# A change to a kernel

A Trainium2 kernel in Tile for eight cores. Each change is traced through the code before it is run; then its result is given, and at the end why.

## The reference

~~~python
import numpy as np
import jax
import jax.numpy as jnp
def _softmax(x, axis=-1):
    return jax.nn.softmax(x, axis=axis)
def _gelu(x):
    return jax.nn.gelu(x, approximate=True)
def _silu(x):
    return jax.nn.silu(x)
def _sigmoid(x):
    return jax.nn.sigmoid(x)
def _layernorm(x, axis=-1, eps=1e-05):
    m = jnp.mean(x, axis=axis, keepdims=True)
    v = jnp.var(x, axis=axis, keepdims=True)
    return (x - m) / jnp.sqrt(v + eps)
def _scatter_add(tgt, idx, src, axis=0):
    return tgt.at[idx].add(src)
def _segment_sum(src, seg, n):
    return jax.ops.segment_sum(src, seg, n)
kernel_name = 'mk_flamingo_gated_d1_seqx_r2_99710b'
def setup_float32(seed: int=0):
    np.random.seed(seed)
    _w = jnp.asarray
    def _rec_inputs():
        import jax
        import jax.numpy as jnp
        _rk = jax.random.key(0)
        x = -0.000125 + 0.9999 * jax.random.normal(jax.random.fold_in(_rk, 1), (4, 2048, 512), jnp.float32)
        _lenS = 2048 - jax.random.randint(jax.random.fold_in(_rk, 7), (4,), 0, max(1, 2048 // 4) + 1, jnp.int32)
        _lenS2 = 77 - jax.random.randint(jax.random.fold_in(_rk, 8), (4,), 0, max(1, 77 // 4) + 1, jnp.int32)
        _ctx_1024P = jax.random.normal(jax.random.fold_in(_rk, 11), (4, 16, 512), jnp.float32)
        _ctx_1024c = jax.random.dirichlet(jax.random.fold_in(_rk, 511), 0.3 * jnp.ones((16,), jnp.float32), (4, 77))
        _ctx_1024t = jnp.einsum('bsk,bkd->bsd', _ctx_1024c, _ctx_1024P)
        _ctx_1024t = _ctx_1024t * jax.lax.rsqrt(jnp.mean(jnp.square(_ctx_1024t)) + 1e-12) * 0.953939
        ctx_1024 = 4.13588e-05 + 0.999923 * (_ctx_1024t + 0.3 * jax.random.normal(jax.random.fold_in(_rk, 611), (4, 77, 512), jnp.float32))
        _g = jax.random.normal(jax.random.fold_in(_rk, 9001), (2, 1), jnp.float32)
        _g = jnp.sign(_g) * jnp.maximum(jnp.abs(_g), 1.0) + (_g == 0) * 1.0
        g_xattn = _g[0]
        g_ffn = _g[1]
        return (x, ctx_1024, g_xattn, g_ffn)
    x, ctx_1024, g_xattn, g_ffn = _rec_inputs()
    def _L0_xattn_setup():
        import jax, jax.numpy as jnp
        import numpy as np
        key = jax.random.key(0)
        k1, k2 = jax.random.split(key)
        hidden_states = jax.random.normal(k1, (8, 2048, 512), dtype=jnp.float32)
        visual_hidden_state = jax.random.normal(k2, (8, 512, 512), dtype=jnp.float32)
        return {'hidden_states': hidden_states, 'visual_hidden_state': visual_hidden_state}
    _L0_xattn_all = _L0_xattn_setup()
    _L0_xattn_in = {k: v for k, v in _L0_xattn_all.items() if k in ()}
    del _L0_xattn_all
    def _L0_ffn_setup():
        import jax, jax.numpy as jnp
        import numpy as np
        ALPHA = 1.0
        key = jax.random.key(0)
        ks = jax.random.split(key, 7)
        B, S, IN, OUT = (8, 4096, 512, 512)
        RANK, DDIM, UDIM = (4, 100, 50)
        return {'hidden_states': jax.random.normal(ks[0], (B, S, IN), dtype=jnp.float32), 'W': jax.random.normal(ks[1], (OUT, IN), dtype=jnp.float32) * 0.02, 'b': jax.random.normal(ks[2], (OUT,), dtype=jnp.float32) * 0.02, 'lora_down': jax.random.normal(ks[3], (RANK, DDIM), dtype=jnp.float32) * 0.1, 'lora_up': jax.random.normal(ks[4], (UDIM, RANK), dtype=jnp.float32) * 0.1, 'down_aux': jax.random.normal(ks[5], (DDIM, IN), dtype=jnp.float32) * 0.03, 'up_aux': jax.random.normal(ks[6], (OUT, UDIM), dtype=jnp.float32) * 0.03}
    _L0_ffn_all = _L0_ffn_setup()
    _L0_ffn_in = {k: v for k, v in _L0_ffn_all.items() if k in ('W', 'b', 'lora_down', 'lora_up', 'down_aux', 'up_aux')}
    del _L0_ffn_all
    return {'x': x, 'ctx_1024': ctx_1024, 'g_xattn': g_xattn, 'g_ffn': g_ffn, 'L0_ffn_W': _L0_ffn_in['W'], 'L0_ffn_b': _L0_ffn_in['b'], 'L0_ffn_lora_down': _L0_ffn_in['lora_down'], 'L0_ffn_lora_up': _L0_ffn_in['lora_up'], 'L0_ffn_down_aux': _L0_ffn_in['down_aux'], 'L0_ffn_up_aux': _L0_ffn_in['up_aux']}
def reference_float32(x, ctx_1024, g_xattn, g_ffn, L0_ffn_W, L0_ffn_b, L0_ffn_lora_down, L0_ffn_lora_up, L0_ffn_down_aux, L0_ffn_up_aux):
    import jax
    import jax.numpy as jnp
    def _L0_xattn_ref(hidden_states, visual_hidden_state):
        import jax, jax.numpy as jnp
        import numpy as np
        fusion_scores = jnp.einsum('bsd,bvd->bsv', hidden_states, visual_hidden_state)
        fusion_probs = jax.nn.softmax(fusion_scores, axis=-1)
        fusion_output = jnp.einsum('bsv,bvd->bsd', fusion_probs, visual_hidden_state)
        return fusion_output
    def _L0_ffn_ref(hidden_states, W, b, lora_down, lora_up, down_aux, up_aux):
        import jax, jax.numpy as jnp
        import numpy as np
        ALPHA = 1.0
        lilora_weight = up_aux @ (lora_up @ (lora_down @ down_aux))
        base = jnp.einsum('bsi,oi->bso', hidden_states, W) + b
        delta = jnp.einsum('bsi,oi->bso', hidden_states, lilora_weight)
        return base + ALPHA * delta
    x = x + jnp.tanh(g_xattn[0]) * _L0_xattn_ref(_layernorm(x, axis=-1), ctx_1024)
    x = x + jnp.tanh(g_ffn[0]) * _L0_ffn_ref(_layernorm(x, axis=-1), L0_ffn_W, L0_ffn_b, L0_ffn_lora_down, L0_ffn_lora_up, L0_ffn_down_aux, L0_ffn_up_aux)
    return x
_drawn_inputs = setup_float32
def setup_float32(seed=0):
    import zlib
    import numpy as np
    out = dict(_drawn_inputs(seed))
    spreads = {}
    factors = {'L0_ffn_b': 4.324,
     'L0_ffn_lora_down': 3.111,
     'L0_ffn_lora_up': 3.38,
     'L0_ffn_down_aux': 3.202,
     'L0_ffn_up_aux': 3.347}
    for name, (base, spread) in spreads.items():
        noise = np.random.default_rng([zlib.crc32(name.encode()), seed]).standard_normal(out[name].shape)
        drawn = base * np.exp(spread * noise) if base else spread * noise
        out[name] = jnp.asarray(drawn.astype(out[name].dtype))
    for name, factor in factors.items():
        out[name] = (out[name] * factor).astype(out[name].dtype)
    return out
def setup_inputs():
    return {k: jnp.asarray(v).astype(jnp.bfloat16) for k, v in setup_float32(0).items()}
def reference(**inputs):
    out = reference_float32(**{k: v.astype(jnp.float32) for k, v in inputs.items()})
    return jax.tree.map(lambda v: v.astype(jnp.bfloat16), out)
~~~

## The kernel

This version passes the check below.

~~~python
from concourse import bass, mybir
from concourse.libnrt import PhysicalAddress, get_dma_mask_from_physical, logical_to_physical_core_id
AF = mybir.ActivationFunctionType
ALU = mybir.AluOpType
BF = mybir.dt.bfloat16
F32 = mybir.dt.float32
ET = mybir.EngineType
R, T, P, D, V = 8, 8, 128, 512, 77
VE = V + 2
EPS = 1e-5
ARMS = 128
UP = 72
def input_shard_spec():
    return {
        "x": (("core_a", "core_b"), "hbm", None),
        "ctx_1024": (("core_a", "core_b"), None, None),
    }
def kernel(tc, ins, outs):
    nc = tc.nc
    with (
        tc.sbuf_pool(name="const", bufs=1) as cp,
        tc.sbuf_pool(name="work", bufs=3) as wp,
        tc.psum_pool(name="ps", bufs=1) as pp,
        tc.manual_schedule(engines={ET.PE, ET.DVE, ET.Activation, ET.SP, ET.Pool}),
        nc.allow_non_contiguous_dma(reason="50x4 factor read transposed"),
    ):
        body(nc, tc, cp, wp, pp, ins, outs)
class Planner:
    HOP = {ET.PE: 0.21, ET.Activation: 0.20, ET.DVE: 0.20, ET.Pool: 0.2}
    OWN = {ET.PE: 0.0, ET.Activation: 0.14, ET.DVE: 0.12, ET.Pool: 0.1}
    def __init__(self):
        self.ops, self.writer, self.readers = [], {}, {}
    def load(self, buf, at):
        self.ops.append(dict(eng=None, dur=0.0, fn=None, deps=set(), at=at, due=None))
        self.writer[buf] = len(self.ops) - 1
        self.readers[buf] = []
    def either(self, ac, dv, fn, r=(), w=()):
        i = len(self.ops)
        on_dve = i in ON_DVE
        self.add(ET.DVE if on_dve else ET.Activation, dv if on_dve else ac, lambda: fn(on_dve), r=r, w=w)
        self.ops[i]["alt"] = {ET.Activation: ac, ET.DVE: dv}
    def add(self, eng, dur, fn, r=(), w=(), due=None, at=0.0):
        i, deps = len(self.ops), set()
        for b in r:
            if b in self.writer:
                deps.add(self.writer[b])
        for b in w:
            if b in self.writer:
                deps.add(self.writer[b])
            deps.update(self.readers.get(b, ()))
        deps.discard(i)
        self.ops.append(dict(eng=eng, dur=dur, fn=fn, deps=deps, at=at, due=due))
        for b in r:
            self.readers.setdefault(b, []).append(i)
        for b in w:
            self.writer[b], self.readers[b] = i, []
    def hop(self, a, b):
        if a["eng"] is None:
            return 0.0
        return self.OWN[b["eng"]] if a["eng"] == b["eng"] else self.HOP[b["eng"]]
    def emit(self, order, filler):
        if not order:
            order = [i for i, o in enumerate(self.ops) if o["eng"] is not None]
        for i in order:
            filler() if i < 0 else self.ops[i]["fn"]()
ON_DVE = {37, 50, 69, 70, 88, 114, 127, 166, 267}
ORDER = [
    20, -1, -1, -1, -1, -1, -1, -1, -1, -1, -1, -1, -1, -1, -1, -1, -1, -1, -1, -1, -1, 36, 21, 22, 30, 37, 31,
    -1, -1, 23, 38, 34, 25, 24, 26, 51, 39, 27, 35, 40, 28, 32, 29, 41, 43, 42, 57, 33, 44, 63, 54, 45, 64, 87,
    89, 46, 52, 58, 88, 55, 53, 60, 47, 90, 61, 48, 56, 113, 141, 75, 49, 62, 71, 91, 50, 72, 115, 65, 59, 76, 94,
    80, 77, 92, 116, 66, 95, 81, 93, 142, 102, 117, 118, 143, 96, 82, 69, 144, 97, 167, 83, 73, 84, 98, 74, 168,
    99, 78, 119, 114, 170, 67, 145, 100, 85, 171, 68, 101, 120, 169, 139, 70, 104, 129, 121, 107, 140, 79, 122,
    103, 108, 86, 105, 123, 146, 109, 219, 106, 111, 128, 124, 147, 110, 125, 148, 112, 149, 126, 165, 127, 155,
    150, 166, 130, 131, 133, 132, 151, 137, 191, 134, 220, 152, 221, 172, 135, 193, 153, 181, 136, 192, 157, 138,
    156, 222, 154, 163, 173, 194, 159, 223, 195, 196, 174, 160, 198, 245, 175, 158, 180, 197, 199, 161, 246, 176,
    200, 247, 162, 177, 248, 201, 164, 178, 217, 249, 179, 207, 202, 218, 203, 182, 183, 185, 184, 186, 204, 189,
    243, 224, 187, 205, 233, 225, 188, 244, 208, 226, 209, 190, 227, 206, 211, 215, 228, 212, 229, 213, 250, 230,
    214, 210, 251, 231, 259, 252, 235, 216, 253, 234, 232, 241, 237, 254, 238, 255, 239, 236, 240, 256, 258, 257,
    242, 260, 261, 263, 262, 264, 267, 265, 266, 268,
]
def body(nc, tc, sp, wp, pp, ins, outs):
    x = ins["x"].rearrange("b s d -> (b s) d").rearrange("(p t) d -> p t d", p=P)
    ctx = ins["ctx_1024"].rearrange("b s d -> (b s) d")
    out = outs[0].rearrange("b s d -> (b s) d").rearrange("(r p t) d -> p r t d", r=R, p=P)
    W = ins["L0_ffn_W"].rearrange("(c p) i -> p c i", p=P)
    upa = ins["L0_ffn_up_aux"].rearrange("(c p) u -> p c u", p=P)
    def sb(shape, dt, name):
        return sp.tile(shape, dt, name=name)
    every = sb([P, T, R, D], BF, "every")
    x_sb = [sb([P, n, D], BF, f"x_sb{i}") for i, n in enumerate((1, 1, 2, 4))]
    y_sb = [sb([P, D], BF, f"y{t}") for t in range(T)]
    W_sb = [sb([P, D], BF, f"w{c}") for c in range(4)]
    C = sb([VE, D], BF, "C")
    Cc = sb([V, D], BF, "Cc")
    ident = sb([P, P], BF, "ident")
    gx = sb([P, 2], BF, "gx")
    ld = sb([4, 100], BF, "ld")
    luT = sb([4, UP], BF, "luT")
    da = sb([100, D], BF, "da")
    ua = sb([P, 4, UP], BF, "ua")
    warm = sb([P, 256], BF, "warm")
    def xt(t):
        k, o = ((0, 0), (1, 0), (2, 0), (2, 1), (3, 0), (3, 1), (3, 2), (3, 3))[t]
        return x_sb[k][:, o]
    nc.scalar.preload_act_table_set("natural_log_exp_and_others")
    nc.vector.memset(luT[:, 50:UP], 0.0)
    nc.vector.memset(ua[:, :, 50:UP], 0.0)
    nc.vector.memset(ident[:], 1.0)
    nc.vector.memset(warm[:], 0.0)
    nc.vector.memset(C[64:VE, :], 0.0)
    nc.sync.dma_start(out=Cc[:], in_=ctx)
    nc.sync.dma_start(out=x_sb[0][:], in_=x[:, 0:1])
    nc.sync.dma_start(out=ld[:], in_=ins["L0_ffn_lora_down"][:, :])
    nc.sync.dma_start(out=da[:], in_=ins["L0_ffn_down_aux"][:, :])
    nc.sync.dma_start(out=ua[:, :, 0:50], in_=upa)
    for c in range(4):
        nc.sync.dma_start(out=W_sb[c][:], in_=W[:, c])
    nc.sync.dma_start(out=x_sb[1][:], in_=x[:, 1:2])
    nc.sync.dma_start(out=C[0:V, :], in_=ctx)
    nc.sync.dma_start(out=C[V + 1 : V + 2, :], in_=ins["L0_ffn_b"][:].unsqueeze(0))
    nc.sync.dma_start(out=x_sb[2][:], in_=x[:, 2:4])
    nc.sync.dma_start(out=x_sb[3][:], in_=x[:, 4:8])
    nc.gpsimd.dma_start(out=luT[:, 0:50], in_=ins["L0_ffn_lora_up"][:, :].rearrange("u r -> r u"))
    nc.gpsimd.dma_start(out=gx[:, 0:1], in_=ins["g_xattn"][:].unsqueeze(0).to_broadcast([P, 1]))
    nc.gpsimd.dma_start(out=gx[:, 1:2], in_=ins["g_ffn"][:].unsqueeze(0).to_broadcast([P, 1]))
    nc.gpsimd.affine_select(out=ident[:], in_=ident[:], pattern=[[-1, P]], compare_op=ALU.is_equal,
                            fill=0.0, base=0, channel_multiplier=1)
    eps = sb([P, 1], F32, "eps")
    nc.vector.memset(eps[:], EPS)
    cT = sb([P, 4, VE], BF, "cT")
    nc.vector.memset(cT[:, :, V : V + 1], 1.0)
    nc.vector.memset(cT[:, :, V + 1 : VE], 0.0)
    pl = Planner()
    for buf, at in (("Cc", 2.25), ("x0", 2.8), ("ld", 2.85), ("da", 3.5), ("ua", 3.85), ("w0", 4.35), ("w1", 4.75),
                    ("w2", 5.15), ("w3", 5.55), ("x1", 5.95), ("C", 6.25), ("x2", 7.2), ("x3", 7.2), ("x4", 8.8),
                    ("x5", 8.8), ("x6", 8.8), ("x7", 8.8), ("luT", 2.95), ("gx", 4.0), ("ident", 2.6)):
        pl.load(buf, at)
    bank = [pp.tile([P, D], F32, name=f"bank{k}") for k in range(8)]
    tp = bank[6][:].bitcast(BF).rearrange("p (k c q) -> p k c q", k=2, c=4)
    mp = bank[7][:].bitcast(BF)
    warm_ps = bank[0][:, 0:P]
    def filler():
        nc.tensor.matmul(warm_ps, lhsT=warm[:, 0:P], rhs=warm[:, 0:P], start=True, stop=True)
    NB = 4
    def rot(shape, dt, name, n=NB):
        return [sb(shape, dt, f"{name}_{k}") for k in range(n)]
    xT, E, pT, u = rot([P, 4, P], BF, "xT"), rot([P, V], BF, "E"), rot([VE, P], BF, "pT"), rot([P, D], F32, "u")
    PXa = sb([P, NB, VE], BF, "PX")
    PX = [PXa[:, k] for k in range(NB)]
    mv, b6 = rot([P, 2], F32, "mv"), rot([P, 6], F32, "b6")
    ln0, rs, nb, sm, v1, ln1, r2 = (rot([P, 1], F32, n) for n in ("ln0", "rs", "nb", "sm", "v1", "ln1", "r2"))
    pj = rot([P, V], F32, "pj")
    tg = sb([P, 2], F32, "tg")
    t1, t2 = tg[:, 0:1], tg[:, 1:2]
    WT = sb([P, 4, D], BF, "WT")
    WTc = WT[:].rearrange("p i (c q) -> p i c q", c=4)
    CW = sb([VE, D], BF, "CW")
    G = sb([V, V], BF, "G")
    A = sb([100, UP], BF, "A")
    M = sb([UP, D], BF, "M")
    uT = sb([UP, 4, P], BF, "uT")
    cb6, cmv, cc = sb([V, 6], F32, "cb6"), sb([V, 2], F32, "cmv"), sb([V, D], BF, "cc")
    ge = sb([P, 2], F32, "ge")
    def cp(dve, out, in_, scale=None):
        if dve:
            nc.vector.tensor_scalar_mul(out, in_, scale) if scale is not None else nc.vector.tensor_copy(out, in_)
        else:
            nc.scalar.mul(out, in_, scale) if scale is not None else nc.scalar.copy(out, in_)
    DV, AC, PEN = ET.DVE, ET.Activation, ET.PE
    DUE0, STEP = 9.0, 2.6
    def tile_front(t):
        k, q, Sb = t % NB, t % 2, 4 + t % 2
        kk = lambda n: f"{n}{k}"
        S = bank[Sb][:, 0:V]
        def f():
            for ic in range(4):
                nc.tensor.transpose(tp[:, q, ic, :], xt(t)[:, ic * P : (ic + 1) * P], ident[:])
        pl.add(PEN, 0.22, f, r=[f"x{t}", "ident"], w=["b6"])
        pl.either(0.48, 0.335, lambda v: cp(v, xT[k][:], tp[:, q]), r=["b6"], w=[kk("xT")])
        pl.add(DV, 0.60, lambda: nc.vector.bn_stats(b6[k][:], xt(t)), r=[f"x{t}"], w=[kk("b6")])
        pl.add(DV, 0.075, lambda: nc.vector.bn_aggr(mv[k][:], b6[k][:]), r=[kk("b6")], w=[kk("mv")])
        pl.add(DV, 0.07, lambda: nc.vector.tensor_scalar_mul(PX[k][:, V : V + 1], mv[k][:, 0:1], -1.0),
               r=[kk("mv")], w=[kk("pxm")])
        pl.add(AC, 0.19, lambda: nc.scalar.activation(out=ln0[k][:], in_=mv[k][:, 1:2], func=AF.Ln, bias=eps[:]),
               r=[kk("mv")], w=[kk("ln0")])
        pl.add(AC, 0.10, lambda: nc.scalar.activation(out=rs[k][:], in_=ln0[k][:], func=AF.Exp, scale=-0.5),
               r=[kk("ln0")], w=[kk("rs")])
        def f():
            for ic in range(4):
                nc.tensor.matmul(S, lhsT=xT[k][:, ic, :], rhs=cT[:, ic, 0:V], start=ic == 0, stop=ic == 3)
        pl.add(PEN, 0.14, f, r=[kk("xT"), "cT"], w=[f"b{Sb}"])
        pl.add(DV, 0.145, lambda: nc.vector.reduce_max(out=nb[k][:], in_=S, axis=mybir.AxisListType.X, negate=True),
               r=[f"b{Sb}"], w=[kk("nb")])
        pl.add(DV, 0.07, lambda: nc.vector.tensor_mul(nb[k][:], nb[k][:], rs[k][:]),
               r=[kk("nb"), kk("rs")], w=[kk("nb")])
        pl.add(AC, 0.40, lambda: nc.scalar.activation(out=E[k][:], in_=S, func=AF.Exp, scale=rs[k][:], bias=nb[k][:],
                                                      accum_out=sm[k][:]),
               r=[f"b{Sb}", kk("nb"), kk("rs")], w=[kk("E"), kk("sm")])
        pl.add(DV, 0.075, lambda: nc.vector.reciprocal(sm[k][:], sm[k][:]), r=[kk("sm")], w=[kk("sm")])
        pl.add(DV, 0.23, lambda: nc.vector.tensor_scalar(out=PX[k][:, 0:V], in0=E[k][:], scalar1=sm[k][:],
                                                         scalar2=t1, op0=ALU.mult, op1=ALU.mult),
               r=[kk("E"), kk("sm"), "tg"], w=[kk("px")])
        pts = mp[0:VE, q * P : (q + 1) * P]
        pl.add(PEN, 0.06, lambda: nc.tensor.transpose(pts, PX[k], ident[:]),
               r=[kk("px"), kk("pxm"), "pxt", "ident"], w=["b7"])
        pl.either(0.16, 0.14, lambda v: cp(v, pT[k][:], pts), r=["b7"], w=[kk("pT")])
    def tile_back(t):
        k, q, Sb, Zb, Ub = t % NB, t % 2, 4 + t % 2, t % 2, 2 + t % 2
        kk = lambda n: f"{n}{k}"
        S, Z, U = bank[Sb][:, 0:V], bank[Zb][:], bank[Ub][:]
        H = [slice(0, 256), slice(256, 512)] if t == 0 else [slice(0, 512)]
        zb = [f"b{Zb}", f"b{Zb}h"] if t == 0 else [f"b{Zb}"]
        if t == 0:
            z_open = []
            for c in range(4):
                def f(c=c):
                    for ic in range(4):
                        nc.tensor.matmul(Z.rearrange("p (c q) -> p c q", c=4)[:, c], lhsT=xT[k][:, ic, :],
                                         rhs=WTc[:, ic, c], start=not z_open, stop=False,
                                         skip_group_check=True)
                        z_open.append(c)
                pl.add(PEN, 0.22, f, r=[kk("xT"), f"WT{c}"], w=zb)
        else:
            def f():
                for ic in range(4):
                    nc.tensor.matmul(Z, lhsT=xT[k][:, ic, :], rhs=WT[:, ic, :], start=ic == 0, stop=False)
            pl.add(PEN, 0.86, f, r=[kk("xT"), "WT0", "WT1", "WT2", "WT3"], w=[f"b{Zb}", f"b{Zb}h"])
        pl.add(PEN, 0.22, lambda: nc.tensor.matmul(U, lhsT=ident[:], rhs=xt(t), start=True, stop=False),
               r=[f"x{t}", "ident"], w=[f"b{Ub}", f"b{Ub}h"])
        pl.add(PEN, 0.04, lambda: nc.tensor.matmul(S, lhsT=pT[k][0:V, :], rhs=G[:], start=False, stop=True,
                                                   skip_group_check=True),
               r=[kk("pT"), "G"], w=[f"b{Sb}"])
        pl.add(PEN, 0.22, lambda: nc.tensor.matmul(U, lhsT=pT[k][:], rhs=C[:], start=False, stop=True),
               r=[kk("pT"), "C"], w=[f"b{Ub}"])
        for h, sl in enumerate(H):
            pl.add(PEN, 0.22 / len(H), lambda sl=sl: nc.tensor.matmul(
                Z[:, sl], lhsT=pT[k][:], rhs=CW[:, sl], start=False, stop=True, skip_group_check=t == 0),
                r=[kk("pT"), f"CW{h}"] if t == 0 else [kk("pT"), "CW0", "CW1"], w=[zb[h]])
        pl.add(DV, 0.21, lambda: nc.vector.tensor_tensor_reduce(
            out=pj[k][:], in0=PX[k][:, 0:V], in1=S, scale=2.0 / D, scalar=mv[k][:, 1:2], op0=ALU.mult, op1=ALU.add,
            accum_out=v1[k][:]), r=[kk("px"), f"b{Sb}", kk("mv")], w=[kk("v1"), kk("pj")])
        pl.add(DV, 0.07, lambda: nc.vector.tensor_scalar_max(v1[k][:], v1[k][:], 0.0), r=[kk("v1")], w=[kk("v1")])
        pl.add(AC, 0.19, lambda: nc.scalar.activation(out=ln1[k][:], in_=v1[k][:], func=AF.Ln, bias=eps[:]),
               r=[kk("v1")], w=[kk("ln1")])
        pl.add(AC, 0.10, lambda: nc.scalar.activation(out=r2[k][:], in_=ln1[k][:], func=AF.Exp, scale=-0.5),
               r=[kk("ln1")], w=[kk("r2")])
        pl.either(0.48, 0.66, lambda v: cp(v, u[k][:], U), r=[f"b{Ub}"], w=[kk("u")])
        for h, sl in enumerate(H):
            pl.add(DV, 0.12 + 0.54 / len(H), lambda sl=sl: nc.vector.scalar_tensor_tensor(
                out=y_sb[t][:, sl], in0=Z[:, sl], scalar=r2[k][:], in1=u[k][:, sl], op0=ALU.mult, op1=ALU.add),
                r=[zb[h], kk("r2"), kk("u")], w=[f"y{t}{h}"], due=DUE0 + STEP * t - (0.5 if t == 0 and h == 0 else 0))
    pl.add(DV, 0.60, lambda: nc.vector.bn_stats(cb6[:], Cc[:]), r=["Cc"], w=["cb6"])
    pl.add(DV, 0.075, lambda: nc.vector.bn_aggr(cmv[:], cb6[:]), r=["cb6"], w=["cmv"])
    pl.add(DV, 0.26, lambda: nc.vector.tensor_scalar(out=cc[:], in0=Cc[:], scalar1=cmv[:, 0:1], scalar2=None,
                                                     op0=ALU.subtract), r=["Cc", "cmv"], w=["cc"])
    cTp = mp[:, 0 : 4 * (V + 1)].rearrange("p (c v) -> p c v", c=4)
    def f():
        for ic in range(4):
            nc.tensor.transpose(cTp[:, ic, 0:V], cc[:, ic * P : (ic + 1) * P], ident[0:V, 0:V])
    pl.add(PEN, 0.13, f, r=["cc", "ident"], w=["b7"])
    pl.either(0.31, 0.225, lambda v: cp(v, cT[:, :, 0:V], cTp[:, :, 0:V]), r=["b7"],
           w=["cT"])
    pl.add(AC, 0.1, lambda: nc.scalar.activation(out=ge[:], in_=gx[:], func=AF.Exp, scale=-2.0), r=["gx"], w=["ge"])
    pl.add(DV, 0.07, lambda: nc.vector.tensor_scalar(out=ge[:], in0=ge[:], scalar1=1e30, scalar2=1.0, op0=ALU.min,
                                                     op1=ALU.add), r=["ge"], w=["ge"])
    pl.add(DV, 0.08, lambda: nc.vector.reciprocal(ge[:], ge[:]), r=["ge"], w=["ge"])
    pl.add(DV, 0.07, lambda: nc.vector.tensor_scalar(out=tg[:], in0=ge[:], scalar1=2.0, scalar2=-1.0, op0=ALU.mult,
                                                     op1=ALU.add), r=["ge"], w=["tg"])
    pl.add(DV, 0.07, lambda: nc.vector.tensor_copy(PXa[:, :, V + 1 : VE],
                                                   t2.unsqueeze(1).to_broadcast([P, NB, 1])), r=["tg"], w=["pxt"])
    A_ps = bank[5][0:100, 0:UP]
    pl.add(PEN, 0.08, lambda: nc.tensor.matmul(A_ps, lhsT=ld[:], rhs=luT[:], start=True, stop=True),
           r=["ld", "luT"], w=["b5"])
    pl.either(0.1, 0.12, lambda v: cp(v, A[:], A_ps), r=["b5"], w=["A"])
    M_ps = bank[7][0:UP, :]
    pl.add(PEN, 0.22, lambda: nc.tensor.matmul(M_ps, lhsT=A[:], rhs=da[:], start=True, stop=True),
           r=["A", "da"], w=["b7"])
    pl.either(0.48, 0.66, lambda v: cp(v, M[:], M_ps), r=["b7"], w=["M"])
    uT_ps = bank[5][0:UP, 0:256].bitcast(BF).rearrange("p (c q) -> p c q", c=4)
    def f():
        for c in range(4):
            nc.tensor.transpose(uT_ps[:, c, :], ua[:, c, :], ident[:])
    pl.add(PEN, 0.22, f, r=["ua", "ident"], w=["b5"])
    pl.either(0.48, 0.335, lambda v: cp(v, uT[:], uT_ps), r=["b5"], w=["uT"])
    tile_front(0)
    for c, b in enumerate((2, 3, 1, 5)):
        wps = bank[b][:].rearrange("p (i q) -> p i q", i=4)
        def f(c=c, wps=wps):
            for ic in range(4):
                nc.tensor.matmul(wps[:, ic, :], lhsT=W_sb[c][:, ic * P : (ic + 1) * P], rhs=ident[:],
                                 start=ic == 0, stop=False, skip_group_check=True)
        pl.add(PEN, 0.22, f, r=[f"w{c}", "ident"], w=[f"b{b}", f"b{b}h"])
        def f(c=c, wps=wps):
            for ic in range(4):
                nc.tensor.matmul(wps[:, ic, :], lhsT=M[:, ic * P : (ic + 1) * P], rhs=uT[:, c, :],
                                 start=False, stop=True, skip_group_check=True)
        pl.add(PEN, 0.22, f, r=["M", "uT"], w=[f"b{b}", f"b{b}h"])
        pl.either(0.57, 0.66, lambda v, c=c, wps=wps: cp(v, WTc[:, :, c], wps, t2),
                  r=[f"b{b}", f"b{b}h", "tg"], w=[f"WT{c}"])
    G_ps = bank[0][0:V, 0:V]
    def f():
        for ic in range(4):
            nc.tensor.matmul(G_ps, lhsT=cT[:, ic, 0:V], rhs=cT[:, ic, 0:V], start=ic == 0, stop=ic == 3)
    pl.add(PEN, 0.14, f, r=["cT"], w=["b0"])
    pl.either(0.12, 0.14, lambda v: cp(v, G[:], G_ps, 0.5), r=["b0"], w=["G"])
    CW_ps = bank[3][0:VE, :]
    CW_v = CW_ps.rearrange("p (c q) -> p c q", c=4)
    cw_open = []
    for c in range(4):
        def f(c=c):
            for ic in range(4):
                nc.tensor.matmul(CW_v[:, c], lhsT=cT[:, ic, :], rhs=WTc[:, ic, c], start=not cw_open,
                                 stop=ic == 3, skip_group_check=True)
                cw_open.append(c)
        pl.add(PEN, 0.22, f, r=["cT", f"WT{c}"], w=["b3" if c < 2 else "b3h"])
    for h in range(2):
        sl = slice(256 * h, 256 * h + 256)
        pl.either(0.27, 0.335, lambda v, sl=sl: cp(v, CW[:, sl], CW_ps[:, sl]), r=[("b3", "b3h")[h]], w=[f"CW{h}"])
    for t in range(T):
        if t:
            tile_front(t)
        tile_back(t)
    pl.emit(ORDER, filler)
    gather(nc, tc, every, y_sb, out)
def pieces():
    near, far = (1, 4), (4, 8)
    todo = [(0, slice(0, 256), [near, far]), (0, slice(256, 512), [near, far]), (1, slice(0, D), [near, far])]
    todo += [(t, slice(0, D), [(1, 8)]) for t in range(2, T)]
    k, res = 0, []
    for t, cols, groups in todo:
        res.append((t, cols, [(a, b, k + i) for i, (a, b) in enumerate(groups)]))
        k += len(groups)
    return k, res
def gather(nc, tc, every, y_sb, out):
    n_sems, todo = pieces()
    with tc.collective(replica_groups=[list(range(R))], shared_outs=[every[:]], sems=n_sems) as cc_:
        for arm in tc.SwitchCoreId([ET.Pool, ET.SP], n=ARMS):
            rank = arm.logical % R
            def phys(r):
                return logical_to_physical_core_id(arm.logical - rank + r, arm.node_id_4, trn_type="TRN2")
            root = phys(0)
            if rank == 0:
                cc_.wait_entry_barrier(synchronizes=[every[:]])
                for t, cols, groups in todo:
                    nc.sync.dma_start(out=out[:, 0, t, cols], in_=y_sb[t][:, cols])
                    for a, b, k in groups:
                        n = sum(bin(get_dma_mask_from_physical(phys(r), root)).count("1") for r in range(a, b))
                        cc_.wait_inc(cc_.sems[k], n, acquire=[every[:, t, a:b, cols]])
                        nc.sync.dma_start(out=out[:, a:b, t, cols], in_=every[:, t, a:b, cols])
            else:
                pa = PhysicalAddress.from_phys(root, node_id=arm.node_id_4)
                mask = get_dma_mask_from_physical(phys(rank), root)
                for t, cols, groups in todo:
                    k = next(k for a, b, k in groups if a <= rank < b)
                    cc_.remote_dma(
                        every[:, t, rank, cols], y_sb[t][:, cols], remote_sem=cc_.sems[k],
                        pid=pa.pnc, routing_id=pa.rid, dma_engine_mask=mask,
                    )
~~~

## The check

Each version is built for the chip and then run in the instruction-level simulator with its race detector on. The run must end, and the outputs must be finite and agree with the reference within bounds. A version can fail by a data race, a semaphore race, a deadlock, NaN or inf, wrong values, a read of memory that it has not written, or a refusal by the build. The simulator fills memory that was never written with NaN and refuses most reads of bytes that still belong to an earlier tile. Tile gives a tile its slot at its first write; tiles of one tag take their slots in the order in which the code first writes them, while other ready work may be reordered; a deadlock over slots is found when the kernel is built.

## Change 1, to the kernel above

~~~diff
--- before.py
+++ after.py
@@ -10,6 +10,9 @@
 EPS = 1e-5
 ARMS = 128
 UP = 72
+SPLIT = 5
+Z0 = (0, 0)
+CWB = (3, 1)
 def input_shard_spec():
     return {
         "x": (("core_a", "core_b"), "hbm", None),
@@ -63,19 +66,19 @@
             order = [i for i, o in enumerate(self.ops) if o["eng"] is not None]
         for i in order:
             filler() if i < 0 else self.ops[i]["fn"]()
-ON_DVE = {37, 50, 69, 70, 88, 114, 127, 166, 267}
+ON_DVE = {37, 62, 114, 179, 192, 267}
 ORDER = [
-    20, -1, -1, -1, -1, -1, -1, -1, -1, -1, -1, -1, -1, -1, -1, -1, -1, -1, -1, -1, -1, 36, 21, 22, 30, 37, 31,
-    -1, -1, 23, 38, 34, 25, 24, 26, 51, 39, 27, 35, 40, 28, 32, 29, 41, 43, 42, 57, 33, 44, 63, 54, 45, 64, 87,
-    89, 46, 52, 58, 88, 55, 53, 60, 47, 90, 61, 48, 56, 113, 141, 75, 49, 62, 71, 91, 50, 72, 115, 65, 59, 76, 94,
-    80, 77, 92, 116, 66, 95, 81, 93, 142, 102, 117, 118, 143, 96, 82, 69, 144, 97, 167, 83, 73, 84, 98, 74, 168,
-    99, 78, 119, 114, 170, 67, 145, 100, 85, 171, 68, 101, 120, 169, 139, 70, 104, 129, 121, 107, 140, 79, 122,
-    103, 108, 86, 105, 123, 146, 109, 219, 106, 111, 128, 124, 147, 110, 125, 148, 112, 149, 126, 165, 127, 155,
-    150, 166, 130, 131, 133, 132, 151, 137, 191, 134, 220, 152, 221, 172, 135, 193, 153, 181, 136, 192, 157, 138,
-    156, 222, 154, 163, 173, 194, 159, 223, 195, 196, 174, 160, 198, 245, 175, 158, 180, 197, 199, 161, 246, 176,
-    200, 247, 162, 177, 248, 201, 164, 178, 217, 249, 179, 207, 202, 218, 203, 182, 183, 185, 184, 186, 204, 189,
-    243, 224, 187, 205, 233, 225, 188, 244, 208, 226, 209, 190, 227, 206, 211, 215, 228, 212, 229, 213, 250, 230,
-    214, 210, 251, 231, 259, 252, 235, 216, 253, 234, 232, 241, 237, 254, 238, 255, 239, 236, 240, 256, 258, 257,
+    20, -1, -1, -1, -1, -1, -1, -1, -1, -1, -1, -1, -1, -1, -1, -1, -1, -1, -1, -1, -1, 36, 21, 22, 30, 38, 31,
+    -1, -1, 23, 34, 25, 37, 24, 26, 51, 39, 27, 40, 35, 28, 43, 29, 41, 32, 44, 57, 42, 54, 33, 45, 60, 87, 46,
+    89, 52, 58, 88, 47, 61, 90, 48, 55, 53, 91, 63, 62, 49, 113, 64, 56, 75, 115, 71, 94, 92, 50, 65, 114, 93, 66,
+    59, 95, 193, 76, 72, 69, 77, 96, 67, 116, 80, 97, 68, 219, 103, 118, 120, 70, 98, 81, 73, 117, 84, 99, 74,
+    121, 78, 82, 141, 100, 79, 119, 129, 83, 101, 122, 139, 85, 104, 123, 105, 86, 140, 102, 107, 124, 142, 111,
+    108, 125, 245, 109, 106, 144, 165, 110, 143, 145, 194, 126, 146, 112, 166, 128, 196, 147, 127, 195, 148, 197,
+    167, 130, 149, 131, 191, 133, 168, 137, 132, 150, 134, 169, 151, 172, 135, 155, 192, 170, 152, 136, 181, 173,
+    171, 220, 153, 217, 138, 222, 156, 157, 218, 174, 221, 159, 154, 175, 160, 246, 223, 247, 161, 176, 248, 198,
+    177, 163, 158, 199, 178, 243, 162, 200, 249, 179, 207, 201, 164, 183, 182, 244, 202, 180, 185, 203, 189, 186,
+    187, 224, 204, 188, 184, 225, 205, 233, 226, 209, 190, 227, 208, 206, 215, 211, 228, 212, 229, 213, 250, 214,
+    230, 210, 251, 231, 259, 252, 235, 216, 253, 234, 232, 241, 237, 254, 238, 255, 239, 236, 240, 256, 258, 257,
     242, 260, 261, 263, 262, 264, 267, 265, 266, 268,
 ]
 def body(nc, tc, sp, wp, pp, ins, outs):
@@ -209,33 +212,33 @@
         kk = lambda n: f"{n}{k}"
         S, Z, U = bank[Sb][:, 0:V], bank[Zb][:], bank[Ub][:]
         H = [slice(0, 256), slice(256, 512)] if t == 0 else [slice(0, 512)]
-        zb = [f"b{Zb}", f"b{Zb}h"] if t == 0 else [f"b{Zb}"]
+        zk = Z0 if t == 0 else (Zb,)
         if t == 0:
-            z_open = []
+            z_open = set()
             for c in range(4):
                 def f(c=c):
                     for ic in range(4):
-                        nc.tensor.matmul(Z.rearrange("p (c q) -> p c q", c=4)[:, c], lhsT=xT[k][:, ic, :],
-                                         rhs=WTc[:, ic, c], start=not z_open, stop=False,
+                        nc.tensor.matmul(bank[Z0[c // 2]][:, c * P : (c + 1) * P], lhsT=xT[k][:, ic, :],
+                                         rhs=WTc[:, ic, c], start=c // 2 not in z_open, stop=False,
                                          skip_group_check=True)
-                        z_open.append(c)
-                pl.add(PEN, 0.22, f, r=[kk("xT"), f"WT{c}"], w=zb)
+                        z_open.add(c // 2)
+                pl.add(PEN, 0.22, f, r=[kk("xT"), f"WT{c}"], w=[f"b{Z0[c // 2]}"])
         else:
             def f():
                 for ic in range(4):
                     nc.tensor.matmul(Z, lhsT=xT[k][:, ic, :], rhs=WT[:, ic, :], start=ic == 0, stop=False)
-            pl.add(PEN, 0.86, f, r=[kk("xT"), "WT0", "WT1", "WT2", "WT3"], w=[f"b{Zb}", f"b{Zb}h"])
+            pl.add(PEN, 0.86, f, r=[kk("xT"), "WT0", "WT1", "WT2", "WT3"], w=[f"b{Zb}"])
         pl.add(PEN, 0.22, lambda: nc.tensor.matmul(U, lhsT=ident[:], rhs=xt(t), start=True, stop=False),
-               r=[f"x{t}", "ident"], w=[f"b{Ub}", f"b{Ub}h"])
+               r=[f"x{t}", "ident"], w=[f"b{Ub}"])
         pl.add(PEN, 0.04, lambda: nc.tensor.matmul(S, lhsT=pT[k][0:V, :], rhs=G[:], start=False, stop=True,
                                                    skip_group_check=True),
                r=[kk("pT"), "G"], w=[f"b{Sb}"])
         pl.add(PEN, 0.22, lambda: nc.tensor.matmul(U, lhsT=pT[k][:], rhs=C[:], start=False, stop=True),
                r=[kk("pT"), "C"], w=[f"b{Ub}"])
         for h, sl in enumerate(H):
-            pl.add(PEN, 0.22 / len(H), lambda sl=sl: nc.tensor.matmul(
-                Z[:, sl], lhsT=pT[k][:], rhs=CW[:, sl], start=False, stop=True, skip_group_check=t == 0),
-                r=[kk("pT"), f"CW{h}"] if t == 0 else [kk("pT"), "CW0", "CW1"], w=[zb[h]])
+            pl.add(PEN, 0.22 / len(H), lambda h=h, sl=sl: nc.tensor.matmul(
+                bank[zk[h]][:, sl], lhsT=pT[k][:], rhs=CW[:, sl], start=False, stop=True, skip_group_check=t == 0),
+                r=[kk("pT"), f"CW{h}"] if t == 0 else [kk("pT"), "CW0", "CW1"], w=[f"b{zk[h]}"])
         pl.add(DV, 0.21, lambda: nc.vector.tensor_tensor_reduce(
             out=pj[k][:], in0=PX[k][:, 0:V], in1=S, scale=2.0 / D, scalar=mv[k][:, 1:2], op0=ALU.mult, op1=ALU.add,
             accum_out=v1[k][:]), r=[kk("px"), f"b{Sb}", kk("mv")], w=[kk("v1"), kk("pj")])
@@ -246,9 +249,9 @@
                r=[kk("ln1")], w=[kk("r2")])
         pl.either(0.48, 0.66, lambda v: cp(v, u[k][:], U), r=[f"b{Ub}"], w=[kk("u")])
         for h, sl in enumerate(H):
-            pl.add(DV, 0.12 + 0.54 / len(H), lambda sl=sl: nc.vector.scalar_tensor_tensor(
-                out=y_sb[t][:, sl], in0=Z[:, sl], scalar=r2[k][:], in1=u[k][:, sl], op0=ALU.mult, op1=ALU.add),
-                r=[zb[h], kk("r2"), kk("u")], w=[f"y{t}{h}"], due=DUE0 + STEP * t - (0.5 if t == 0 and h == 0 else 0))
+            pl.add(DV, 0.12 + 0.54 / len(H), lambda h=h, sl=sl: nc.vector.scalar_tensor_tensor(
+                out=y_sb[t][:, sl], in0=bank[zk[h]][:, sl], scalar=r2[k][:], in1=u[k][:, sl], op0=ALU.mult, op1=ALU.add),
+                r=[f"b{zk[h]}", kk("r2"), kk("u")], w=[f"y{t}{h}"], due=DUE0 + STEP * t - (0.5 if t == 0 and h == 0 else 0))
     pl.add(DV, 0.60, lambda: nc.vector.bn_stats(cb6[:], Cc[:]), r=["Cc"], w=["cb6"])
     pl.add(DV, 0.075, lambda: nc.vector.bn_aggr(cmv[:], cb6[:]), r=["cb6"], w=["cmv"])
     pl.add(DV, 0.26, lambda: nc.vector.tensor_scalar(out=cc[:], in0=Cc[:], scalar1=cmv[:, 0:1], scalar2=None,
@@ -289,33 +292,32 @@
             for ic in range(4):
                 nc.tensor.matmul(wps[:, ic, :], lhsT=W_sb[c][:, ic * P : (ic + 1) * P], rhs=ident[:],
                                  start=ic == 0, stop=False, skip_group_check=True)
-        pl.add(PEN, 0.22, f, r=[f"w{c}", "ident"], w=[f"b{b}", f"b{b}h"])
+        pl.add(PEN, 0.22, f, r=[f"w{c}", "ident"], w=[f"b{b}"])
         def f(c=c, wps=wps):
             for ic in range(4):
                 nc.tensor.matmul(wps[:, ic, :], lhsT=M[:, ic * P : (ic + 1) * P], rhs=uT[:, c, :],
                                  start=False, stop=True, skip_group_check=True)
-        pl.add(PEN, 0.22, f, r=["M", "uT"], w=[f"b{b}", f"b{b}h"])
+        pl.add(PEN, 0.22, f, r=["M", "uT"], w=[f"b{b}"])
         pl.either(0.57, 0.66, lambda v, c=c, wps=wps: cp(v, WTc[:, :, c], wps, t2),
-                  r=[f"b{b}", f"b{b}h", "tg"], w=[f"WT{c}"])
+                  r=[f"b{b}", "tg"], w=[f"WT{c}"])
     G_ps = bank[0][0:V, 0:V]
     def f():
         for ic in range(4):
             nc.tensor.matmul(G_ps, lhsT=cT[:, ic, 0:V], rhs=cT[:, ic, 0:V], start=ic == 0, stop=ic == 3)
     pl.add(PEN, 0.14, f, r=["cT"], w=["b0"])
     pl.either(0.12, 0.14, lambda v: cp(v, G[:], G_ps, 0.5), r=["b0"], w=["G"])
-    CW_ps = bank[3][0:VE, :]
-    CW_v = CW_ps.rearrange("p (c q) -> p c q", c=4)
-    cw_open = []
+    cw_open = set()
     for c in range(4):
         def f(c=c):
             for ic in range(4):
-                nc.tensor.matmul(CW_v[:, c], lhsT=cT[:, ic, :], rhs=WTc[:, ic, c], start=not cw_open,
-                                 stop=ic == 3, skip_group_check=True)
-                cw_open.append(c)
-        pl.add(PEN, 0.22, f, r=["cT", f"WT{c}"], w=["b3" if c < 2 else "b3h"])
+                nc.tensor.matmul(bank[CWB[c // 2]][0:VE, c * P : (c + 1) * P], lhsT=cT[:, ic, :],
+                                 rhs=WTc[:, ic, c], start=CWB[c // 2] not in cw_open, stop=ic == 3,
+                                 skip_group_check=True)
+                cw_open.add(CWB[c // 2])
+        pl.add(PEN, 0.22, f, r=["cT", f"WT{c}"], w=[f"b{CWB[c // 2]}"])
     for h in range(2):
         sl = slice(256 * h, 256 * h + 256)
-        pl.either(0.27, 0.335, lambda v, sl=sl: cp(v, CW[:, sl], CW_ps[:, sl]), r=[("b3", "b3h")[h]], w=[f"CW{h}"])
+        pl.either(0.27, 0.335, lambda v, h=h, sl=sl: cp(v, CW[:, sl], bank[CWB[h]][0:VE, sl]), r=[f"b{CWB[h]}"], w=[f"CW{h}"])
     for t in range(T):
         if t:
             tile_front(t)
@@ -323,9 +325,9 @@
     pl.emit(ORDER, filler)
     gather(nc, tc, every, y_sb, out)
 def pieces():
-    near, far = (1, 4), (4, 8)
-    todo = [(0, slice(0, 256), [near, far]), (0, slice(256, 512), [near, far]), (1, slice(0, D), [near, far])]
-    todo += [(t, slice(0, D), [(1, 8)]) for t in range(2, T)]
+    near, far, half = (1, 4), (4, 8), (slice(0, 256), slice(256, 512))
+    todo = [(0, h, [near, far]) for h in half] + [(t, h, [(1, 8)]) for t in range(1, SPLIT) for h in half]
+    todo += [(t, slice(0, D), [(1, 8)]) for t in range(SPLIT, T)]
     k, res = 0, []
     for t, cols, groups in todo:
         res.append((t, cols, [(a, b, k + i) for i, (a, b) in enumerate(groups)]))
~~~

### Trace

1. Hunks in order.
 - Constants `SPLIT = 5`, `Z0 = (0, 0)`, `CWB = (3, 1)`.
 - `ON_DVE` and `ORDER`: new engine picks and new emission order.
 - `tile_back`: tile 0's Z goes through `bank[Z0[c // 2]]`, `z_open` becomes a set keyed on `c // 2`, and the `...h` names are dropped.
 - W loop: same banks 2, 3, 1, 5, with the `h` names dropped.
 - CW: halves move to banks 3 and 1, with `cw_open` keyed on `CWB[c // 2]`.
 - `pieces`: tiles 1 to 4 are sent in halves to ranks 1..7 as one group, and tiles 5 to 7 whole.

2. Op numbers are needed to read `ORDER`. The loads take 0..19. The ctx, gate and factor ops take 20..35, and `tile_front(0)` takes 36..50 (15 ops). The W loop takes 51..62, G takes 63 and 64, the CW matmuls take 65..68 and their copies 69 and 70. `tile_back(0)` runs 71..86: Z for c=0..3 is 71..74, U is 75, S plus G is 76, U plus C is 77, the CW halves into Z are 78 and 79, `tensor_tensor_reduce` is 80, r2 is 83, u is 84, y is 85 and 86. After that each front takes 15 ops and each back 11: front 1 is 87..101, back 1 is 102..112, and back 7 ends at 268. This agrees with the last entry of `ORDER`.

3. `ON_DVE = {37, 62, 114, 179, 192, 267}`: is each an `either` op? 37 is xT of tile 0, 62 is WT3, 114 is xT of tile 2, 179 = 165+14 is pT of tile 4, 192 is xT of tile 5, 267 = 258+9 is u of tile 7. All were built by `pl.either`, and both branches of `cp` are legal PSUM-to-SBUF copies with bf16 or fp32 output. Closed.

4. Does the new order read anything before it is written? WT0 is op 53, then 62 (WT3), 56 (WT1), 59 (WT2). The order has `53, 91, 63, 62, 49, 113, 64, 56, 75, 115, 71, ... 65, 114, 93, 66, 59, ... 72, 69, ... 67, ... 68, ... 70, ... 73, ... 74, 121, 78, ... 79`. Each Z and CW matmul follows its WT: 71 and 65 after 53, 72 and 66 after 56, 73 and 67 after 59, 74 and 68 after 62. Copy 64 reads G out of bank 0 before 71 opens that bank. Copy 56 empties bank 3 before 65, and 59 empties bank 1 before 67. 69 empties bank 3 before 103 opens U of tile 1 there, and 94 (S of tile 1, bank 5) follows 62. No premature read among these.

5. CW in two banks: c=0 (op 65) finds 3 not in `cw_open`, so start is true at ic=0 only, because `cw_open.add(CWB[c // 2])` sits in the ic loop. c=1 goes on in bank 3 with start false: the bits of columns 128..255 were cleared by 65, so its first matmul overwrites and the other three add. c=2 (op 67) starts bank 1 and c=3 follows likewise. The key is the bank itself, so each bank is cleared once. Correct.

6. Tile 0's Z uses another key: `start=c // 2 not in z_open` with `z_open.add(c // 2)`, while the target is `bank[Z0[c // 2]]` and `Z0 = (0, 0)`. Does bank 0 get two starts? Run it:
 - op 71, c=0, ic=0: `z_open` is empty, start true, and bank 0's bits are cleared on all four quadrants (xT gives 128 output rows). Columns 0..127 are written, and ic=1..3 add.
 - op 72, c=1: 0 is in the set, start false. Columns 128..255 have clear bits, so ic=0 overwrites and ic=1..3 add.
 - op 73, c=2, ic=0: key 1 is not in the set, so start is true again, in bank 0.
 - op 74, c=3: key 1 is now present, start false, columns 384..511 overwrite and then add.

7. What does that second start do to columns 0..255? The Trainium skill's page on PSUM states that a `first_mm` matmul clears the written bits, not the data, over the whole 2 KiB bank on the quadrants written, whichever columns it writes. So after 73 the sums in columns 0..255 are still stored but their bits are clear. That is harmless if nothing adds there afterwards, or if 78 had come before 73.

8. The order settles it: `81, 73, 117, 84, 99, 74, 121, 78, 82, 141, 100, 79`. Op 78 follows 73 and 74. It is `bank[zk[h]][:, sl]` with h=0, `sl` = 0:256, `rhs=CW[:, sl]`, `start=False`. With clear bits it overwrites, so Z[:, 0:256] becomes only the pT·CW product and xT·WT is lost. Op 79 on columns 256..511 finds the bits set by 73 and 74 and adds correctly. The old code had `start=not z_open` with one list for the bank, hence one start.

9. Does a check stop it? Both matmuls carry `skip_group_check=True` for t == 0, so the group check is off. PE writes land in issue order, and Z's readers depend on bank 0, so there is no race.

10. Size of the error: op 85 computes y0[:, 0:256] = Z·r2 + u. The missing term is tanh(g_ffn)·x·(W + lilora)ᵀ. W alone gives about 0.02·√512 ≈ 0.45; with the scaled factors the low-rank weight is near 0.14 per element, so the term is of order 3. |g| ≥ 1 makes tanh at least 0.76. This hits 256 of 512 columns in one row of eight on every core, finite but far from the reference.

11. Remaining: tiles 1..7 use `start=ic == 0` in one accumulation, unaffected. `pieces` gives 4 + 8 + 3 = 15 semaphores. Sender and root both walk the same `todo`; for group (1, 8) every rank 1..7 finds one k, and root's n sums over range(1, 8). Halves 0:256 and 256:512 cover D. The limit on collective semaphores is not printed.

12. Weighing: emission order, semaphores and the CW move hold. The double start in bank 0 is certain on every schedule, raises no error, and leaves finite numbers. The forecast is wrong values in tile 0's first 256 columns.

Verdict before the run: it gives wrong values (chance of passing: 3 in 100).

### Result

The version gave wrong values.

~~~text
AssertionError: relative error 1.688573e-01 > 2e-2
assert 0.1688572689074152 < 0.02
~~~

## Trying a fix

Steps 6 to 8 found this fault: relative error 1.688573e-01 against 2e-2 comes from op 73's second start in bank 0, after which op 78 overwrites the x·W sums. The start must be keyed on `Z0[c // 2]`, the bank, as `cw_open` is.

~~~diff
--- before.py
+++ after.py
@@ -220,7 +220,7 @@
                     for ic in range(4):
                         nc.tensor.matmul(bank[Z0[c // 2]][:, c * P : (c + 1) * P], lhsT=xT[k][:, ic, :],
-                                         rhs=WTc[:, ic, c], start=c // 2 not in z_open, stop=False,
+                                         rhs=WTc[:, ic, c], start=Z0[c // 2] not in z_open, stop=False,
                                          skip_group_check=True)
-                        z_open.add(c // 2)
+                        z_open.add(Z0[c // 2])
                 pl.add(PEN, 0.22, f, r=[kk("xT"), f"WT{c}"], w=[f"b{Z0[c // 2]}"])
         else:
~~~

With `Z0 = (0, 0)`, only op 71 at ic=0 starts bank 0. Ops 72, 73 and 74 find clear bits on their columns and then add, and ops 78 and 79 add to both halves. No operand, order, tile or semaphore changes, so no new hazard arises. The new emission order and the 15 semaphores already reached the value comparison. A second numerical fault hidden by the first is the small remaining risk. Chance of passing: 96 in 100.

The patched version passed the check.

The pass confirms, in the build and the simulator, that one start for bank 0 cures the fault; it was not run on a chip. It adds no order and gives up nothing of the change. The two edited lines were tried only together. On paper, with `Z0 = (0, 0)`, the `start` line alone would do; the `add` line keeps the key right for other tables. `cw_open` is already keyed by bank, so no other place needs mending.

## Why change 1 failed

The deciding rule is from the Trainium skill's page on PSUM: a starting matmul clears the written bits, not the data, over the whole 2 KiB bank on the quadrants written. Before the change `start=not z_open` asked one list for the whole bank, so only op 71 started it, whatever the later order. A chip would be harmed too; the page records this overwrite as measured on trn2, without an error.

The trace in hindsight. The forecast of wrong values was right, and steps 6 to 8 decided it. One side remark is false: step 1 has tiles 1 to 4 sent to ranks 1..7, but `cc_.remote_dma` targets `root`, so ranks 1..7 send those halves to rank 0, as step 11 reads it; the verdict does not rest on this. Recounted, 4 + 8 + 3 = 15 semaphores holds. Step 11 left the limit on collective semaphores open as unprinted; the patched version keeps the same 15 and settles it for the build and simulator. Its pass also bears out, in the simulator, step 5's split of CW over banks 3 and 1 and step 4's order. No second fault showed.

To carry over. When accumulation groups are spread over a table of PSUM banks, check that the set deciding `start` is keyed by what a start clears, which is the bank on the quadrants written, and run it with the table's actual values. Two keys for one bank on the same quadrants give two starts. The second clears the first group's written bits, and a later accumulating matmul into that group's columns then overwrites its sums.
